# A change to a kernel

A Trainium2 kernel in raw Bass. Each change is traced through the code before it is run; then its result is given, and at the end why.

## The inputs

From the reference program:

~~~python
kernel_name = 'mk_vit_tower_cls_d2_tok_img768_r4_ee7c51'
~~~

The reference program's inputs, by name, type and shape:

~~~text
x: float32 [32, 3, 96, 96]
cls_tok: float32 [1, 1, 192]
L0_tok_ln_weight: float32 [3840]
L0_tok_ln_bias: float32 [3840]
L0_tok_proj_weight: float32 [192, 3840]
L0_tok_proj_bias: float32 [192]
L0_attn_W_qkv: float32 [192, 576]
L0_attn_b_qkv: float32 [576]
L0_ffn_ln1_g: float32 [192]
L0_ffn_ln1_b: float32 [192]
L0_ffn_qkv_w: float32 [192, 576]
L0_ffn_qkv_b: float32 [576]
L0_ffn_proj_w: float32 [192, 192]
L0_ffn_proj_b: float32 [192]
L0_ffn_ln2_g: float32 [192]
L0_ffn_ln2_b: float32 [192]
L0_ffn_gate_w: float32 [192, 8]
L0_ffn_w1: float32 [8, 192, 768]
L0_ffn_b1: float32 [8, 768]
L0_ffn_w2: float32 [8, 768, 192]
L0_ffn_b2: float32 [8, 192]
L1_attn_norm_scale: float32 [192]
L1_attn_norm_bias: float32 [192]
L1_attn_W_attn: float32 [192, 576]
L1_attn_b_attn: float32 [576]
L1_attn_W_proj: float32 [192, 192]
L1_attn_b_proj: float32 [192]
L1_attn_sinks: float32 [12]
L1_attn_rezero: float32 [1]
L1_ffn_Ws: float32 [192, 8]
L1_ffn_bs: float32 [8]
L1_ffn_W1: float32 [8, 192, 768]
L1_ffn_b1: float32 [8, 768]
L1_ffn_W2: float32 [8, 768, 192]
L1_ffn_b2: float32 [8, 192]
~~~

## The kernel

This version passes the check below. Parts that the changes do not touch are left out, as marked.

~~~python
from contextlib import ExitStack
import numpy as np
import concourse.bass as bass
from concourse import mybir
F32 = mybir.dt.float32
BF16 = mybir.dt.bfloat16
I32 = mybir.dt.int32
ALU = mybir.AluOpType
ACT = mybir.ActivationFunctionType
AX = mybir.AxisListType
B, C, IMG, PATCH = 32, 3, 96, 16
D = 192
N = (IMG // PATCH) ** 2 + 1
T = B * N
R = 3 * N
TILES = -(-T // R)
TAIL = T - (TILES - 1) * R
PAIRS = (TILES - 1) // 2
KD = 96
H, HD = 12, 16
HP = 32
# ... lines 22 to 31 left out
KT = C * len(SPOTS)
# ... lines 33 to 35 left out
EPS = 1e-5
CHUNK = 4
CHUNKS = [range(a, min(a + CHUNK, TILES)) for a in range(0, TILES, CHUNK)]
BLK = 128
PICKS = (2, 1)
# ... lines 41 to 47 stand in the diff
    def __init__(self, whole):
        self.whole, self.at = whole, 0
    def take(self, shape):
# ... lines 51 to 56 left out
def build(nc, a, out):
    with ExitStack() as ctx:
        def sb(name, shape, dt=F32):
            return ctx.enter_context(nc.sbuf_tensor(name, shape, dt))
        def pb(name, shape, dt=F32):
            return ctx.enter_context(nc.psum_tensor(name, shape, dt))
        def sem(name):
            return ctx.enter_context(nc.semaphore(name))
# ... lines 65 to 90 left out
        W = []
        for l in range(2):
            W.append(dict(
                qkv=sb(f"qkv{l}", [KD, 2, 3 * D]), bqkv=sb(f"bqkv{l}", [R, 3 * D]),
                gain=sb(f"gain{l}", [KD, 2]), shift=sb(f"shift{l}", [KD, 2]),
# ... lines 96 to 104 left out
        h = sb("h", [R, TILES, D])
        xall = sb("xall", [R, TILES, D])
        stats_all = sb("stats_all", [R, TILES, 6])
# ... lines 108 to 113 stand in the diff
        e_store = sb("e_store", [128, 2 * H * R])
        e_room, other = Room(e_store[:]), Room(e_store[:])
        e = [e_room.take([K1, HC, QUADS, R]) for _ in range(2)]
# ... lines 117 to 132 left out
        before = sb("before", [R, EXPERTS, EXPERTS])
# ... lines 134 to 151 left out
        def slots(name, shape, dt=F32):
            return [sb(f"{name}_{p}", shape, dt) for p in range(2)]
# ... lines 154 to 156 left out
        small = slots("small", [R, 16])
        stats = slots("stats", [R, 6])
        minushalf = sb("minushalf", [R, 2])
        xn = slots("xn", [R, D])
        xnT = slots("xnT", [KD, 2, R])
# ... lines 162 to 168 stand in the diff
        qkpad = slots("qkpad", [R, 2, H, HP])
        vone = slots("vone", [K1, H, HP])
        kT = slots("kT", [128, HC, K1])
        qT = slots("qT", [128, HC, R])
# ... lines 173 to 177 left out
        ps = [pb(f"ps{i}", [128, 2, 512]) for i in range(2)]
        pm = [pb(f"pm{i}", [128, 2, 512]) for i in range(2)]
        tok_in = sem("tok_in")
        rest_in = sem("rest_in")
        etok_done = sem("etok_done")
        tokrow_mm, tokrow_done, base_mm = (sem(x) for x in ("tokrow_mm", "tokrow_done", "base_mm"))
        pads_set, masks_cast = sem("pads_set"), sem("masks_cast")
        x_in = [sem(f"x_in{p}") for p in range(2)]
        def sems(names, tag=""):
# ... lines 187 to 195 stand in the diff
        w_in = [sem(f"w_in_{l}") for l in range(2)]
# ... lines 197 to 203 stand in the diff
        out_done = sem("out_done")
        xs = [nc.dram_tensor(f"xs{l}", (BLOCKS[l] * BLK, D), F32, kind="Internal").ap() for l in range(2)]
        ys = [nc.dram_tensor(f"ys{l}", (BLOCKS[l] * BLK, D), F32, kind="Internal").ap() for l in range(2)]
        backs = [16 * PICKS[0], 16 * (PICKS[0] + PICKS[1])]
        block = ctx.enter_context(nc.Block())
        def tile_of(buf, t, n):
            return buf[0:n, t, :] if isinstance(t, int) else buf[0:n, bass.ds(t, 1), :].rearrange("p o d -> p (o d)")
        def hrow(t, n):
            return tile_of(h, t, n)
        def pair(i, l=0):
            return [(0, i * 2, R, i * 2 + l * TILES), (1, i * 2 + 1, R, i * 2 + (1 + l * TILES))]
        def pair_after(i, l=0):
            return [(0, i * 2 + 2, R, i * 2 + (2 + l * TILES)), (1, i * 2 + 3, R, i * 2 + (3 + l * TILES))]
        def tail(l=0):
            return [(0, TILES - 1, TAIL, TILES - 1 + l * TILES)]
        class Steps:
            def __init__(self, eng, s):
                self.eng, self.s, self.base, self.n, self.i, self.per = eng, s, 0, 0, None, 0
            def enter(self, i, per):
                self.base, self.n, self.i, self.per = self.base + self.n, 0, i, per
            def leave(self, passes):
                assert self.n == self.per, (self.n, self.per)
                self.base, self.n, self.i = self.base + passes * self.per, 0, None
            def did(self, ins):
                ins.then_inc(self.s, 1)
                self.n += 1
                return self.n
            def after(self, n):
                v = self.base + n
                self.eng.wait_ge(self.s, v if self.i is None else self.i * self.per + v)
        def two(buf, bank, parts, n):
            return buf[0:parts, bank, 0:2 * R].rearrange("p (c n) -> p c n", c=2)[:, :, 0:n]
        def bias_bank(k):
            return [ps[0][:, 0], ps[0][:, 1], ps[1][:, 0], ps[1][:, 1], pm[0][:, 0], pm[0][:, 1]][k]
        def gatesT_bank(k):
# ... lines 239 to 245 stand in the diff
            return ps[use % 4 // 2][0:parts, use % 2, 0:QUADS * m].rearrange("p (r m) -> p r m", r=QUADS)
        def own_quadrants(bufd, r, n):
            return bufd[HP * r:HP * (r + 1), :, r, 0:n]
# ... lines 249 to 276 left out
        def _(sp):
# ... lines 278 to 282 left out
            for l in range(2):
                sp.dma_start(xs[l].rearrange("(b p) d -> p b d", p=BLK),
                             xb[:].unsqueeze(1).to_broadcast((BLK, BLOCKS[l], D))).then_inc(zero_filled, 16)
# ... lines 286 to 294 left out
            def load_block(l, b):
                at = slice(b * BLK, (b + 1) * BLK) if isinstance(b, int) else bass.ds(b * BLK, BLK)
# ... lines 297 to 299 left out
            def store_block(l, b):
                at = slice(b * BLK, (b + 1) * BLK) if isinstance(b, int) else bass.ds(b * BLK, BLK)
# ... lines 302 to 316 left out
            sp.wait_ge(A["h1_done"], TILES)
            for p in range(2):
                sp.wait_ge(x_in[p], 16 * (PAIRS + 1))
# ... lines 320 to 332 left out
        def _(act):
            def copy(dst, src):
                return nc.scalar.activation(dst, src, ACT.Copy)
            def affine(dst, src, gain, shift, n):
                for c in range(2):
                    last = nc.scalar.activation(dst[:, c, 0:n], src[:, c, 0:n], ACT.Identity,
                                                bias=shift[:, c:c + 1], scale=gain[:, c:c + 1])
                return last
            def tokens(tiles):
                for p, t, n, _ in tiles:
                    act.wait_ge(A["tok_turned"], t + 1)
                    copy(yT[p][:, 0:4, 0:n], ps[p][0:TP, 0, 0:4 * R].rearrange("p (c n) -> p c n", c=4)[:, :, 0:n]
                         ).then_inc(A["tok_evac_act"], 1)
                for p, t, n, _ in tiles:
                    act.wait_ge(A["weighted"], t + 1)
                    nc.scalar.activation(zin[p][0:n], zin[p][0:n], ACT.Square,
                                         accum_out=small[p][0:n, 7:8]).then_inc(A["squared"], 1)
# ... lines 350 to 368 stand in the diff
                        last = copy(own_quadrants(kTd[p], r, n), three(pm[p], 0, n)[HP * r:HP * (r + 1)])
                    last.then_inc(s["kTd_act"], 1)
                for p, t, n, k in tiles:
                    act.wait_ge(s["kTd_dve"], k + 1)
                    copy(kT[p][:, :, 0:n], three(pm[p], 0, n)).then_inc(s["kT_done"], 1)
# ... lines 374 to 378 left out
                for p, t, n, k in tiles:
                    for c in range(HC):
                        act.wait_ge(s["scoreT_mm"], k * HC + (c + 1))
                        nc.scalar.activation(e[p][0:n + l, c, :, 0:n], score_bank(6 + 3 * p + c, n + l, n), ACT.Exp,
                                             scale=HD ** -0.5).then_inc(s["exp_done"], 1)
# ... lines 384 to 392 stand in the diff
                    act.wait_ge(L["turned2"], k + 1)
                    if t >= 2:
                        act.wait_ge(L["logit_mm"], k - 1)
# ... lines 396 to 400 left out
                    last.then_inc(L["xnT2_done"], 1)
# ... lines 402 to 411 left out
                load_pixels(p, p)
            act.wait_ge(rest_in, REST_IN)
            tokens(pair(0))
# ... lines 415 to 431 stand in the diff
            heads_attention(1, tail(1))
            route(1)
            experts(1)
        @block.gpsimd
        def _(pool):
# ... lines 437 to 440 left out
            nc.gpsimd.memset(means[:], 0.0).then_inc(pads_set, 1)
            nc.gpsimd.memset(minushalf[:], -0.5).then_inc(pool_step, 1)
# ... lines 443 to 447 left out
            def root(tiles, ready, done, src, dst, m=1):
                for p, t, n, k in tiles:
                    pool.wait_ge(ready, k + 1)
                    nc.gpsimd.tensor_tensor(small[p][0:n, dst:dst + m], small[p][0:n, src:src + m],
                                            minushalf[0:n, 0:m], ALU.pow).then_inc(done, 1)
            def pixels(tiles):
                for p, t, n, _ in tiles:
                    pool.wait_ge(A["centred"], t + 1)
                    nc.gpsimd.tensor_tensor(zin[p][0:n], xin[p][0:n], rootcount[0:n], ALU.mult
# ... lines 457 to 464 stand in the diff
                    for c in range(2):
                        nc.gpsimd.tensor_tensor(
                            rot2[p][0:n, :, c::2], qk[p][0:n, :, 1 - c::2],
                            ropesin[0:n, c::2].unsqueeze(1).to_broadcast((n, 2 * H, HD // 2)), ALU.mult
# ... lines 469 to 479 stand in the diff
                        pool.wait_ge(s["y_done"], k + 1)
# ... lines 481 to 487 stand in the diff
                all_roots(M[l]["var_known"], M[l]["roots_done"])
            def experts(l):
                m = M[l]
                pool.wait_ge(m["slots_done"], 1)
                pool.wait_ge(zero_filled, 32)
                pool.wait_ge(L["normed2"], (l + 1) * TILES)
                for t in range(TILES):
                    for j in range(PICKS[l]):
                        at = bass.IndirectOffsetOnAxis(ap=slot[0:rows(t), j, t:t + 1], axis=0)
# ... lines 497 to 499 left out
                for t in range(TILES):
                    for j in range(PICKS[l]):
                        at = bass.IndirectOffsetOnAxis(ap=slot[0:rows(t), j, t:t + 1], axis=0)
# ... lines 503 to 518 stand in the diff
            with pool.Fori(0, PAIRS - 1) as i:
                heads_attention(1, pair(i, 1), pair_after(i, 1))
            heads_attention(1, pair(PAIRS - 1, 1), tail(1))
            heads_attention(1, tail(1))
# ... lines 523 to 525 left out
        def _(dve):
            V = nc.vector
            st = Steps(dve, dve_step)
            def wait_alone(ready, value):
                dve.wait_ge(pads_set, PADS)
                dve.wait_ge(ready, value)
            def row_stats(tiles, src, ready, stats_done, done):
                at = {}
                for p, t, n, k in tiles:
                    wait_alone(ready, k + 1)
                    V.bn_stats(stats[p][0:n], src(p, t, n)).then_inc(stats_done, 1)
                for p, t, n, k in tiles:
                    wait_alone(stats_done, k + 1)
                    at[p] = st.did(V.bn_aggr(small[p][0:n, 0:2], stats[p][0:n]))
                for p, t, n, k in tiles:
                    st.after(at[p])
                    ins = V.tensor_scalar(small[p][0:n, 2:3], small[p][0:n, 1:2], EPS, None, ALU.add)
                    if done is None:
                        at[p] = st.did(ins)
                    else:
                        ins.then_inc(done, 1)
                return at
            def normalise(tiles, src, dst, ready, stats_done, var_ready, root_done, done):
                row_stats(tiles, src, ready, stats_done, var_ready)
                for p, t, n, k in tiles:
                    dve.wait_ge(root_done, k + 1)
                    V.tensor_scalar(dst[p][0:n], src(p, t, n), small[p][0:n, 0:1], small[p][0:n, 4:5],
                                    ALU.subtract, ALU.mult).then_inc(done, 1)
            def from_h(p, t, n):
                return hrow(t, n)
            def pixels(tiles, loads):
                at = {}
                for p, t, n, _ in tiles:
                    dve.wait_ge(x_in[p], loads * 16)
                    at[p] = st.did(V.tensor_tensor_reduce(zin[p][0:n], xin[p][0:n], count[0:n], 1.0 / PD, 0.0,
                                                          ALU.mult, ALU.add, small[p][0:n, 6:7]))
                for p, t, n, _ in tiles:
                    st.after(at[p])
                    V.tensor_scalar(xin[p][0:n], xin[p][0:n], small[p][0:n, 6:7], None, ALU.subtract
                                    ).then_inc(A["centred"], 1)
            def tokens_turned(tiles):
                for p, t, n, _ in tiles:
                    dve.wait_ge(A["tok_turned"], t + 1)
                    V.tensor_copy(yT[p][:, 4:8, 0:n], ps[p][0:TP, 1, 0:4 * R].rearrange(
                        "p (c n) -> p c n", c=4)[:, :, 0:n]).then_inc(A["tok_evac_dve"], 1)
            def tokens(tiles):
                for p, t, n, _ in tiles:
                    dve.wait_ge(A["squared"], t + 1)
                    V.tensor_scalar(small[p][0:n, 8:9], small[p][0:n, 7:8], EPS, None, ALU.add
                                    ).then_inc(A["tok_var"], 1)
                for p, t, n, _ in tiles:
                    dve.wait_ge(A["tok_root"], t + 1)
# ... lines 578 to 585 stand in the diff
                                    pm[p][0:KD, 0, 0:4 * R].rearrange("p (c n) -> p c n", c=4)[:, :, 0:n],
                                    bqk_a[:].unsqueeze(2).to_broadcast((KD, 4, n)), ALU.add
                                    ).then_inc(A["qkv_done"], 1)
                    V.tensor_tensor(v_a[p][0:n], pm[p][0:n, 1, 0:D], bv_a[0:n], ALU.add).then_inc(A["qkv_done"], 1)
                for p, t, n, _ in tiles:
# ... lines 591 to 609 stand in the diff
                    V.memset(qkpad[p][0:n, 0, :, HD], 0.0)
# ... lines 611 to 617 stand in the diff
                s, at = L, {}
                for p, t, n, k in tiles:
                    dve.wait_ge(s["qk_added"], t + 1)
                    at[p] = st.did(V.tensor_tensor(rot[p][0:n], qk[p][0:n],
                                                   ropecos[0:n].unsqueeze(1).to_broadcast((n, 2 * H, HD)), ALU.mult))
                for p, t, n, k in tiles:
                    st.after(at[p])
# ... lines 625 to 647 stand in the diff
                    V.tensor_copy(own_quadrants(kTd[p], r, n), three(pm[p], 0, n)[HP * r:HP * (r + 1)]
                                  ).then_inc(s["kTd_dve"], 1)
                    V.tensor_copy(qT[p][:, :, 0:n], three(pm[p], 1, n)).then_inc(s["qT_done"], 1)
# ... lines 651 to 656 left out
                for p, t, n, k in tiles:
                    dve.wait_ge(s["q_turned"], k + 1)
# ... lines 659 to 688 stand in the diff
                    st.after(at[t])
                    n = st.did(V.bn_aggr(means[0:rows(t), t], stats_all[0:rows(t), t]))
                st.after(n)
                V.tensor_scalar(variances[:], means[:, :, 1], EPS, None, ALU.add).then_inc(ready, 1)
            def route(l):
                m, src = M[l], xall if l == 0 else h
                dve.wait_ge(L["y_done"], (l + 1) * TILES)
                at = [st.did(V.bn_stats(stats_all[0:rows(t), t], src[0:rows(t), t])) for t in range(TILES)]
                all_variances(at, m["var_known"])
                dve.wait_ge(m["roots_done"], 1)
                if l == 0:
                    dve.wait_ge(L["h_added"], TILES)
                for t in range(TILES):
                    n = rows(t)
                    V.tensor_scalar(xall[0:n, t], src[0:n, t], means[0:n, t, 0:1], roots[0:n, t:t + 1],
                                    ALU.subtract, ALU.mult).then_inc(L["normed2"], 1)
                dve.wait_ge(L["logit_mm"], (l + 1) * TILES)
                full = TILES - 1
                for n, tiles in ((R, slice(0, full)), (TAIL, slice(full, TILES))):
                    count = tiles.stop - tiles.start
                    V.tensor_tensor(logits[0:n, tiles], pm[0][0:n, 0, 0:TILES * EXPERTS].rearrange(
                        "r (t e) -> r t e", t=TILES)[:, tiles], bs[0:n, l].unsqueeze(1).to_broadcast(
                        (n, count, EXPERTS)), ALU.add).then_inc(m["logit_done"], 1)
            def choose(l):
# ... lines 713 to 719 left out
                V.tensor_tensor(gates[:], logits[:], top[:].unsqueeze(2).to_broadcast((R, TILES, EXPERTS)),
                                ALU.subtract).then_inc(m["gates_shifted"], 1)
# ... lines 722 to 790 left out
            def experts(l):
# ... lines 792 to 802 left out
                for t in range(TILES):
                    n = rows(t)
                    V.tensor_tensor(h[0:n, t, :], bias_bank(t // 2)[0:n, t % 2 * D:(t % 2 + 1) * D], h[0:n, t, :],
                                    ALU.add).then_inc(m["bias_added"], 1)
                dve.sem_inc(m["y_evac"], Y_CREDIT)
                dve.sem_inc(y_stored[l], 16 * Y_CREDIT)
                def rows_turned(b):
                    dve.wait_ge(m["x_turned"], b + 1)
                    src = pm[0][0:KD, 0, 0:2 * BLK].rearrange("p (c n) -> p c n", c=2)
                    if l == 1:
                        V.tensor_copy(xbT[0:KD], src).then_inc(m["xbT_done"], 2)
                        return
                    for c in range(2):
                        V.tensor_scalar(xbT[0:KD, c], src[:, c], gain2[:, c:c + 1], shift2[:, c:c + 1],
                                        ALU.mult, ALU.add).then_inc(m["xbT_done"], 1)
# ... lines 818 to 832 left out
                at = []
                for t in range(TILES):
                    dve.wait_ge(back_in[t], backs[l])
                    n = rows(t)
                    for j in range(PICKS[l]):
                        ins = V.scalar_tensor_tensor(h[0:n, t, :], back[0:n, j, t, :], weight[0:n, j, t:t + 1],
# ... lines 839 to 841 left out
                        else:
                            st.did(ins)
                            st.after(st.n)
                    if l == 0:
# ... lines 846 to 853 stand in the diff
            for s in range(5):
                for c in range(TC):
# ... lines 856 to 859 left out
                    ins = V.scalar_tensor_tensor(etok[:, c], wsh[:, s, c], gsh[:, s, c:c + 1], etok[:, c],
# ... lines 861 to 866 left out
            V.tensor_tensor(tokrow[:], pm[0][0:1, 0, 0:D], tokbias[:], ALU.add).then_inc(tokrow_done, 1)
# ... lines 868 to 877 left out
            def sink_key(p, n):
                st.did(V.tensor_copy(kT[p][:, :, n], sinks[:]))
                for r in range(QUADS):
                    st.did(V.tensor_copy(kTd[p][HP * r:HP * (r + 1), :, r, n], sinks[HP * r:HP * (r + 1)]))
            pixels(pair(0), 1)
            tokens_turned(pair(0))
# ... lines 884 to 906 stand in the diff
            sink_key(0, TAIL)
            st.after(st.n)
            heads_attention(1, tail(1))
# ... lines 910 to 912 left out
        def _(pe):
            def mm(dst, lhsT, rhs, first=True, last=True):
                return nc.tensor.matmul(dst, lhsT, rhs, start=first, stop=last, skip_group_check=True)
            def turn(dst, src, n):
                return nc.tensor.transpose(dst, src, ident[0:n, 0:n])
            def turn_pixels(tiles):
                for p, t, n, _ in tiles:
                    pe.wait_ge(A["centred"], t + 1)
                    for c in range(TC):
                        last = turn(ps[p][0:TP, c // 4, c % 4 * R:c % 4 * R + n],
                                    xin[p][0:n, c * TP:(c + 1) * TP], n)
                    last.then_inc(A["tok_turned"], 1)
            def tokens(tiles):
                for p, t, n, _ in tiles:
                    pe.wait_ge(A["tok_evac_act"], t + 1)
                    pe.wait_ge(A["tok_evac_dve"], t + 1)
                    for c in range(TC):
                        last = mm(ps[p][0:n, 0, 0:D], yT[p][:, c, 0:n], etok[:, c], c == 0, c == TC - 1)
                    last.then_inc(A["tok_mm"], 1)
            def turn_rows(tiles, banks, ready, done):
                for p, t, n, k in tiles:
                    pe.wait_ge(ready, k + 1)
# ... lines 935 to 953 stand in the diff
                    for j in range(4):
                        for c in range(2):
                            mm(pm[p][0:KD, 0, j * R:j * R + n], w_a[:, c, j * KD:(j + 1) * KD], xnT[p][:, c, 0:n],
                               c == 0, c == 1)
# ... lines 958 to 980 stand in the diff
                        last = turn(pm[p][:, bank, c * R:c * R + n], src[:, c], n)
                    return last
                for p, t, n, k in tiles:
                    pe.wait_ge(s["qk_done"], k + 1)
                    pe.wait_ge(s["v_done"], k + 1)
                    turn_heads(p, n, 1, 0)
                    turn_heads(p, n, 0, 1).then_inc(s["qk_turned"], 1)
                for p, t, n, k in tiles:
                    pe.wait_ge(s["kTd_act"], k + 1)
                    pe.wait_ge(s["qT_done"], k + 1)
# ... lines 991 to 999 left out
                for p, t, n, k in tiles:
                    pe.wait_ge(s["kT_done"], k + 1)
# ... lines 1002 to 1009 left out
                for p, t, n, k in tiles:
                    for c in range(HC):
                        pe.wait_ge(s["exp_done"], k * HC + (c + 1))
                        for r in range(QUADS):
# ... lines 1014 to 1039 stand in the diff
                        last = mm(pm[p][0:n, 0, 0:D], oT[p][:, c, 0:n], w["proj"][:, c], c == 0, c == HC - 1)
                    last.then_inc(s["proj_mm"], 1)
            def route(l):
                def turn_tile(t):
                    k, n = t + l * TILES, rows(t)
                    pe.wait_ge(L["normed2"], k + 1)
                    if t >= 4:
                        pe.wait_ge(L["xnT2_done"], k - 3)
                    for c in range(2):
                        last = turn(two_of_bank(t, n)[:, c], xall[0:n, t, c * KD:(c + 1) * KD], n)
                    last.then_inc(L["turned2"], 1)
                turn_tile(0)
                turn_tile(1)
                for t in range(TILES):
# ... lines 1054 to 1056 left out
                    pe.wait_ge(L["xnT2_done"], k + 1)
# ... lines 1058 to 1060 left out
                    last.then_inc(L["logit_mm"], 1)
            def experts(l):
# ... lines 1063 to 1079 left out
                for t in range(TILES):
                    mm(bias_bank(t // 2)[0:rows(t), t % 2 * D:(t % 2 + 1) * D], gatesT[:, t * R:t * R + rows(t)],
                       W[l]["b2"][:]).then_inc(m["bias_mm"], 1)
# ... lines 1083 to 1135 left out
            mm(pm[0][0:R, 1, 0:D], roles[:, 1, :], clsrow[:], False, True).then_inc(base_mm, 1)
            pe.wait_ge(etok_done, TC)
            pe.wait_ge(pads_set, PADS)
            pe.wait_ge(rest_in, REST_IN)
            pe.wait_ge(masks_cast, 3)
# ... lines 1141 to 1155 stand in the diff
            heads_attention(1, pair(PAIRS - 1, 1), tail(1))
            heads_attention(1, tail(1))
            route(1)
            experts(1)
def constants():
# ... lines 1161 to 1175 left out
    vone = np.zeros((K1, H, HP), np.float32)
# ... lines 1177 to 1215 left out
def laid_out(x):
# ... lines 1217 to 1223 left out
    tokens = np.concatenate([np.zeros((B, 1, KT), np.float32), spots], axis=1).reshape(T, KT)
    tokens = np.pad(tokens, ((0, 2 * (PAIRS + 1) * R - T), (0, 0)))
# ... lines 1226 to 1271 left out
~~~

## The check

Each version is built for the chip and then run in the instruction-level simulator with its race detector on. The run must end, and the outputs must be finite and agree with the reference within bounds. A version can fail by a data race, a semaphore race, a deadlock, NaN or inf, wrong values, a read of memory that it has not written, or a refusal by the build. The simulator fills memory that was never written with NaN and refuses most reads of bytes that still belong to an earlier tile. The race detector takes semaphore waits and drains, with what follows from them, as order. Queue order serves between TensorE's matmuls and transposes, except in the row-tile case below; on another engine it does not order a compute instruction's write after an earlier compute instruction's read, whatever the distance. It also counts as data races, when nothing orders them, two engines on one PSUM bank and 32-partition quadrant, reads included; two matmuls from different row tiles of one tiling mode into one bank and quadrant; and two Pool instructions in which different Q7 cores both read or both write the same 16 partitions, the cores being counted from each operand's start partition. A wait on an engine's compute instruction covers its earlier compute instructions. Most reads of SBUF or PSUM bytes last written under another tensor's name are refused, padding included.

## Change 1, to the kernel above

~~~diff
--- before.py
+++ after.py
@@ -41,7 +41,7 @@
 BLOCKS = [(k * T - EXPERTS) // BLK + EXPERTS for k in PICKS]
 FILLS = -(-T // BLK)
 HALF = FF // 2
-PER_PASS = (8, 2)
+PER_PASS = (4, 0, 2)
 def rows(t):
     return TAIL if t == TILES - 1 else R
 class Room:
@@ -108,6 +108,8 @@
         means = sb("means", [R, TILES, 2])
         variances = sb("variances", [R, TILES])
         roots = sb("roots", [R, TILES])
+        variances_x = sb("variances_x", [R, TILES])
+        roots_x = sb("roots_x", [R, TILES])
         logits = sb("logits", [R, TILES, EXPERTS])
         gates = sb("gates", [R, TILES, EXPERTS])
         earlier = sb("earlier", [R, EXPERTS, EXPERTS])
@@ -162,7 +164,6 @@
         qkT_a = [x.take([KD, 4, R]) for x in rooms0]
         v_a = [x.take([R, D]) for x in rooms0]
         sT_a = [x.take([R, R]) for x in rooms0]
-        x1 = slots("x1", [R, D])
         qk = [x.take([R, 2 * H, HD]) for x in rooms1]
         rot = [x.take([R, 2 * H, HD]) for x in rooms1]
         rot2 = [x.take([R, 2 * H, HD]) for x in rooms1]
@@ -187,9 +188,9 @@
             return {n: sem(n + tag) for n in names.split()}
         A = sems("centred weighted squared tok_var tok_root stats_done var_ready root_done tok_turned tok_evac_act tok_evac_dve tok_mm h0_done normed turned "
                  "xnT_done qkv_mm qkv_done score_mm score_done out_mm h1_done", "_a")
-        L = sems("stats_done var_ready root_done normed turned xnT_done qkv_mm qk_added swapped qk_done v_done qk_turned kTd_act kTd_dve qT_done kT_done "
+        L = sems("normed turned xnT_done qkv_mm qk_added swapped qk_done v_done qk_turned kTd_act kTd_dve qT_done kT_done "
                   "score_mm max_done q_turned qTd_act qTd_dve scoreT_mm exp_done pv_mm oTs_done "
-                  "sums_mm inverted spread_mm oT_done proj_mm x1_done y_done normed2 turned2 xnT2_done logit_mm h_added", "_l")
+                  "sums_mm inverted spread_mm oT_done proj_mm y_done normed2 turned2 xnT2_done logit_mm h_added", "_l")
         M = [sems("var_known roots_done logit_done gates_shifted gates_exp gates_done gatesT_mm gatesT_done bias_mm bias_added keep_done slots_mm "
                   "experts_found slots_done scattered x_turned xbT_done up_mm gelu_done h_turned hbT_done down_mm "
                   "y_evac h_done", f"_m{l}") for l in range(2)]
@@ -197,7 +198,7 @@
         xb_in = [sem(f"xb_in_{l}") for l in range(2)]
         y_stored = [sem(f"y_stored_{l}") for l in range(2)]
         back_in = [sem(f"back_in_{t}") for t in range(TILES)]
-        var1_known, roots1_done = sem("var1_known"), sem("roots1_done")
+        var_known, roots_done = ([sem(f"{x}{l}") for l in range(2)] for x in ("var_known", "roots_done"))
         zero_set, zero_filled = sem("zero_set"), sem("zero_filled")
         dve_step = sem("dve_step")
         pool_step = sem("pool_step")
@@ -239,7 +240,6 @@
             return [pm[1][:, 0], pm[1][:, 1], ps[1][:, 0]][k]
         def three(buf, bank, n, parts=128):
             return buf[0:parts, bank, 0:HC * R].rearrange("p (c n) -> p c n", c=HC)[:, :, 0:n]
-        front = [pm, ps]
         def two_of_bank(t, n):
             return ps[t % 4 // 2][0:KD, t % 2, 0:2 * R].rearrange("p (c n) -> p c n", c=2)[:, :, 0:n]
         def score_bank(use, parts, m):
@@ -350,19 +350,18 @@
             def load_pixels(p, t):
                 at = slice(t * R, (t + 1) * R) if isinstance(t, int) else bass.ds(t * R, R)
                 act.dma_start(xin[p][:], a["x"][at, :]).then_inc(x_in[p], 16)
-            def decay_attention(tiles):
+            def decay_attention(tiles, following=()):
                 for p, t, n, _ in tiles:
                     act.wait_ge(A["turned"], t + 1)
                     copy(xnT[p][:, :, 0:n], two(pm[p], 0, KD, n)).then_inc(A["xnT_done"], 1)
+                tokens(following)
             def project(l, tiles):
                 for p, t, n, k in tiles:
                     act.wait_ge(L["turned"], k + 1)
-                    affine(xnT[p], two(front[l][p], 0, KD, n), W[l]["gain"], W[l]["shift"], n
+                    affine(xnT[p], two(ps[p], 0, KD, n), W[l]["gain"], W[l]["shift"], n
                            ).then_inc(L["xnT_done"], 1)
             def heads_attention(l, tiles, following=()):
                 s = L
-                if l == 0:
-                    project(l, tiles)
                 for p, t, n, k in tiles:
                     act.wait_ge(s["qk_turned"], k + 1)
                     for r in range(QUADS - 1):
@@ -384,9 +383,7 @@
                 for p, t, n, k in tiles:
                     act.wait_ge(s["pv_mm"], k + 1)
                     copy(oTs[p][:, :, 0:n], three(pm[p], 0, n)).then_inc(s["oTs_done"], 1)
-                (tokens if l == 0 else project1)(following)
-            def project1(tiles):
-                project(1, tiles)
+                project(l, following)
             def route(l):
                 for t in range(TILES):
                     k, n = t + l * TILES, rows(t)
@@ -415,17 +412,19 @@
             for p in range(2):
                 load_pixels(p, p + 2)
             with act.Fori(0, PAIRS - 1) as i:
-                decay_attention(pair(i))
-                heads_attention(0, pair(i), pair_after(i))
+                decay_attention(pair(i), pair_after(i))
                 for p in range(2):
                     load_pixels(p, i * 2 + (p + 4))
-            decay_attention(pair(PAIRS - 1))
-            heads_attention(0, pair(PAIRS - 1), tail())
+            decay_attention(pair(PAIRS - 1), tail())
             decay_attention(tail())
-            heads_attention(0, tail())
+            project(0, pair(0))
+            with act.Fori(0, PAIRS - 1) as i:
+                heads_attention(0, pair(i, 0), pair_after(i, 0))
+            heads_attention(0, pair(PAIRS - 1, 0), tail(0))
+            heads_attention(0, tail(0))
             route(0)
             experts(0)
-            project1(pair(0, 1))
+            project(1, pair(0, 1))
             with act.Fori(0, PAIRS - 1) as i:
                 heads_attention(1, pair(i, 1), pair_after(i, 1))
             heads_attention(1, pair(PAIRS - 1, 1), tail(1))
@@ -457,8 +456,10 @@
                                             ).then_inc(A["weighted"], 1)
             def tokens(tiles):
                 root(tiles, A["tok_var"], A["tok_root"], 8, 9)
-            def decay_attention(tiles):
+            def decay_attention(tiles, following=()):
                 root(tiles, A["var_ready"], A["root_done"], 2, 4)
+                pixels(following)
+                tokens(following)
             def rotate(tiles):
                 for p, t, n, k in tiles:
                     pool.wait_ge(L["qk_added"], t + 1)
@@ -469,11 +470,7 @@
                         ).then_inc(L["swapped"], 1)
             def heads_attention(l, tiles, following=()):
                 s = L
-                if l == 0:
-                    root(tiles, s["var_ready"], s["root_done"], 2, 4, 2)
-                    pixels(following)
-                    tokens(following)
-                else:
+                if l == 1:
                     rotate(following)
                 if l == 0:
                     for p, t, n, k in tiles:
@@ -481,7 +478,7 @@
                         nc.gpsimd.tensor_tensor(hrow(t, n), hrow(t, n), tile_of(xall, t, n), ALU.add
                                                 ).then_inc(s["h_added"], 1)
             def all_roots(ready, done):
-                pool.wait_ge(ready, 1)
+                pool.wait_ge(ready, 2 if ready is var_known[0] else 1)
                 nc.gpsimd.tensor_tensor(roots[:], variances[:], minushalf[:, 0:1].to_broadcast((R, TILES)), ALU.pow
                                         ).then_inc(done, 1)
             def route(l):
@@ -503,16 +500,20 @@
                         nc.gpsimd.indirect_dma_start(out=back[0:rows(t), j, t, :], out_offset=None, in_=ys[l],
                                                      in_offset=at).then_inc(back_in[t], 16)
                 if l == 0:
-                    all_roots(var1_known, roots1_done)
+                    all_roots(var_known[1], roots_done[1])
             pixels(pair(0))
             tokens(pair(0))
             with pool.Fori(0, PAIRS - 1) as i:
-                decay_attention(pair(i))
-                heads_attention(0, pair(i), pair_after(i))
-            decay_attention(pair(PAIRS - 1))
-            heads_attention(0, pair(PAIRS - 1), tail())
+                decay_attention(pair(i), pair_after(i))
+            decay_attention(pair(PAIRS - 1), tail())
             decay_attention(tail())
-            heads_attention(0, tail())
+            all_roots(var_known[0], roots_done[0])
+            nc.gpsimd.tensor_tensor(roots_x[:], variances_x[:], minushalf[:, 0:1].to_broadcast((R, TILES)), ALU.pow
+                                    ).then_inc(roots_done[0], 1)
+            with pool.Fori(0, PAIRS - 1) as i:
+                heads_attention(0, pair(i, 0), pair_after(i, 0))
+            heads_attention(0, pair(PAIRS - 1, 0), tail(0))
+            heads_attention(0, tail(0))
             route(0)
             experts(0)
             rotate(pair(0, 1))
@@ -578,8 +579,9 @@
                     dve.wait_ge(A["tok_mm"], t + 1)
                     V.scalar_tensor_tensor(hrow(t, n), ps[p][0:n, 0, 0:D], small[p][0:n, 9:10], base[0:n],
                                            ALU.mult, ALU.add).then_inc(A["h0_done"], 1)
-            def decay_attention(tiles):
+            def decay_attention(tiles, following=(), loads=None):
                 normalise(tiles, from_h, xn, A["h0_done"], A["stats_done"], A["var_ready"], A["root_done"], A["normed"])
+                pixels(following, loads)
                 for p, t, n, _ in tiles:
                     dve.wait_ge(A["qkv_mm"], t + 1)
                     V.tensor_tensor(qkT_a[p][:, :, 0:n],
@@ -591,19 +593,26 @@
                     dve.wait_ge(A["score_mm"], t + 1)
                     V.tensor_tensor(sT_a[p][0:n, 0:n], pm[p][0:n, 0, 0:n], decay[0:n, 0:n], ALU.mult
                                     ).then_inc(A["score_done"], 1)
+                tokens_turned(following)
                 for p, t, n, _ in tiles:
                     dve.wait_ge(A["out_mm"], t + 1)
                     V.tensor_tensor(hrow(t, n), hrow(t, n), pm[p][0:n, 1, 0:D], ALU.add).then_inc(A["h1_done"], 1)
-            def normalise1(tiles):
+                tokens(following)
+            def column(buf, t, n):
+                return buf[0:n, t:t + 1] if isinstance(t, int) else buf[0:n, bass.ds(t, 1)]
+            def normed(l, tiles):
                 for p, t, n, k in tiles:
                     V.tensor_scalar(xn[p][0:n], hrow(t, n), tile_of(means, t, n)[:, 0:1],
-                                    roots[0:n, t:t + 1] if isinstance(t, int) else roots[0:n, bass.ds(t, 1)],
-                                    ALU.subtract, ALU.mult).then_inc(L["normed"], 1)
+                                    column(roots if l else roots_x, t, n), ALU.subtract, ALU.mult
+                                    ).then_inc(L["normed"], 1)
+                    if l == 0:
+                        V.tensor_scalar(tile_of(xall, t, n), hrow(t, n), tile_of(means, t, n)[:, 0:1],
+                                        column(roots, t, n), ALU.subtract, ALU.mult)
             def qkv_added(l, tiles):
                 s, w = L, W[l]
                 for p, t, n, k in tiles:
                     dve.wait_ge(s["qkv_mm"], k + 1)
-                    acc = front[l][p][0:n, 0, 0:2 * D].rearrange("p (h d) -> p h d", d=HD)
+                    acc = ps[p][0:n, 0, 0:2 * D].rearrange("p (h d) -> p h d", d=HD)
                     bias = w["bqkv"][0:n, 0:2 * D].rearrange("p (h d) -> p h d", d=HD)
                     dst = qkpad[p][0:n, :, :, 0:HD].rearrange("p a h d -> p (a h) d") if l == 0 else qk[p][0:n]
                     V.tensor_tensor(dst, acc, bias, ALU.add).then_inc(s["qk_done" if l == 0 else "qk_added"], 1)
@@ -611,7 +620,7 @@
                     if l == 1 and n == TAIL:
                         st.did(V.memset(vone[p][64:K1, :, 0:HD], 0.0))
                         st.after(st.n)
-                    V.tensor_tensor(vone[p][0:n, :, 0:HD], front[l][p][0:n, 1, 0:D].rearrange(
+                    V.tensor_tensor(vone[p][0:n, :, 0:HD], ps[p][0:n, 1, 0:D].rearrange(
                         "p (h d) -> p h d", d=HD), w["bqkv"][0:n, 2 * D:3 * D].rearrange("p (h d) -> p h d", d=HD),
                         ALU.add).then_inc(s["v_done"], 1)
             def rotate(tiles):
@@ -625,23 +634,8 @@
                     dve.wait_ge(s["swapped"], t * 2 + 2)
                     V.tensor_tensor(qkpad[p][0:n, :, :, 0:HD].rearrange("p a h d -> p (a h) d"),
                                     rot[p][0:n], rot2[p][0:n], ALU.add).then_inc(s["qk_done"], 1)
-            def heads_attention(l, tiles, following=(), loads=None):
-                s, w = L, W[l]
-                at = {}
-                if l == 0:
-                    at = row_stats(tiles, from_h, A["h1_done"], s["stats_done"], None)
-                    for p, t, n, k in tiles:
-                        st.after(at[p])
-                        V.scalar_tensor_tensor(small[p][0:n, 3:4], small[p][0:n, 2:3], EPS, small[p][0:n, 1:2],
-                                               ALU.mult, ALU.add).then_inc(s["var_ready"], 1)
-                    for p, t, n, k in tiles:
-                        dve.wait_ge(s["root_done"], k + 1)
-                        V.tensor_scalar(xn[p][0:n], hrow(t, n), small[p][0:n, 0:1], small[p][0:n, 5:6],
-                                        ALU.subtract, ALU.mult).then_inc(s["normed"], 1)
-                        V.tensor_scalar(x1[p][0:n], hrow(t, n), small[p][0:n, 0:1], small[p][0:n, 4:5],
-                                        ALU.subtract, ALU.mult).then_inc(s["x1_done"], 1)
-                    pixels(following, loads)
-                    qkv_added(l, tiles)
+            def heads_attention(l, tiles, following=()):
+                s = L
                 for p, t, n, k in tiles:
                     dve.wait_ge(s["qk_turned"], k + 1)
                     r = QUADS - 1
@@ -659,30 +653,24 @@
                     r = QUADS - 1
                     V.tensor_copy(own_quadrants(qTd[p], r, n), three(pm[p], 1, n)[HP * r:HP * (r + 1)]
                                   ).then_inc(s["qTd_dve"], 1)
-                if l == 1:
-                    normalise1(following)
+                normed(l, following)
                 for p, t, n, k in tiles:
                     dve.wait_ge(s["sums_mm"], k + 1)
                     V.reciprocal(inverse[p][:, 0:n], pm[p][0:H, 1, 0:n]).then_inc(s["inverted"], 1)
-                if l == 0:
-                    tokens_turned(following)
                 for p, t, n, k in tiles:
                     dve.wait_ge(s["spread_mm"], k + 1)
                     V.tensor_tensor(oT[p][:, :, 0:n], oTs[p][:, :, 0:n], three(pm[p], 1, n), ALU.mult
                                     ).then_inc(s["oT_done"], 1)
-                if l == 1:
-                    qkv_added(l, following)
+                qkv_added(l, following)
                 for p, t, n, k in tiles:
                     dve.wait_ge(s["proj_mm"], k + 1)
                     if l == 0:
-                        V.tensor_tensor(tile_of(xall, t, n), pm[p][0:n, 0, 0:D], x1[p][0:n], ALU.add
+                        V.tensor_tensor(tile_of(xall, t, n), pm[p][0:n, 0, 0:D], tile_of(xall, t, n), ALU.add
                                         ).then_inc(s["y_done"], 1)
                     else:
                         V.scalar_tensor_tensor(hrow(t, n), pm[p][0:n, 0, 0:D], rezero[0:n, 0:1], hrow(t, n),
                                                ALU.mult, ALU.add).then_inc(s["y_done"], 1)
-                if l == 0:
-                    tokens(following)
-                else:
+                if l == 1:
                     rotate(following)
             def all_variances(at, ready):
                 for t in range(TILES):
@@ -846,8 +834,8 @@
                         dve.wait_ge(m["h_done"], t + 1)
                         at.append(st.did(V.bn_stats(stats_all[0:n, t], h[0:n, t])))
                 if l == 0:
-                    all_variances(at, var1_known)
-                    dve.wait_ge(roots1_done, 1)
+                    all_variances(at, var_known[1])
+                    dve.wait_ge(roots_done[1], 1)
             V.memset(xbT[KD:KD + 1, 0], 1.0).then_inc(pads_set, 1)
             dve.wait_ge(tok_in, TOK_IN)
             at = {}
@@ -884,23 +872,35 @@
             tokens(pair(0))
             with dve.Fori(0, PAIRS - 1) as i:
                 st.enter(i, PER_PASS[0])
-                decay_attention(pair(i))
-                heads_attention(0, pair(i), pair_after(i), i + 2)
+                decay_attention(pair(i), pair_after(i), i + 2)
                 st.leave(PAIRS - 1)
-            decay_attention(pair(PAIRS - 1))
-            heads_attention(0, pair(PAIRS - 1), tail(), PAIRS + 1)
+            decay_attention(pair(PAIRS - 1), tail(), PAIRS + 1)
             decay_attention(tail())
+            dve.wait_ge(A["h1_done"], TILES)
+            at = [st.did(V.bn_stats(stats_all[0:rows(t), t], h[0:rows(t), t])) for t in range(TILES)]
+            all_variances(at, var_known[0])
+            dve.wait_ge(var_known[0], 1)
+            V.scalar_tensor_tensor(variances_x[:], variances[:], EPS, means[:, :, 1], ALU.mult, ALU.add
+                                   ).then_inc(var_known[0], 1)
+            dve.wait_ge(roots_done[0], 2)
+            normed(0, pair(0))
+            qkv_added(0, pair(0))
+            with dve.Fori(0, PAIRS - 1) as i:
+                st.enter(i, PER_PASS[1])
+                heads_attention(0, pair(i), pair_after(i))
+                st.leave(PAIRS - 1)
+            heads_attention(0, pair(PAIRS - 1), tail())
             heads_attention(0, tail())
             route(0)
             experts(0)
             for p in range(2):
                 sink_key(p, R)
             st.after(st.n)
-            normalise1(pair(0, 1))
+            normed(1, pair(0, 1))
             qkv_added(1, pair(0, 1))
             rotate(pair(0, 1))
             with dve.Fori(0, PAIRS - 1) as i:
-                st.enter(i, PER_PASS[1])
+                st.enter(i, PER_PASS[2])
                 heads_attention(1, pair(i, 1), pair_after(i, 1))
                 st.leave(PAIRS - 1)
             heads_attention(1, pair(PAIRS - 1, 1), tail(1))
@@ -935,19 +935,19 @@
                     for c in range(2):
                         last = turn(banks[p][0:KD, 0, c * R:c * R + n], xn[p][0:n, c * KD:(c + 1) * KD], n)
                     last.then_inc(done, 1)
-            def turn_normed(l, tiles):
-                turn_rows(tiles, front[l], L["normed"], L["turned"])
+            def turn_normed(tiles):
+                turn_rows(tiles, ps, L["normed"], L["turned"])
             def project(l, tiles):
                 w = W[l]
                 for p, t, n, k in tiles:
                     pe.wait_ge(L["xnT_done"], k + 1)
                     for c in range(2):
-                        mm(front[l][p][0:n, 0, 0:2 * D], xnT[p][:, c, 0:n], w["qkv"][:, c, 0:2 * D], c == 0, c == 1)
+                        mm(ps[p][0:n, 0, 0:2 * D], xnT[p][:, c, 0:n], w["qkv"][:, c, 0:2 * D], c == 0, c == 1)
                     for c in range(2):
-                        last = mm(front[l][p][0:n, 1, 0:D], xnT[p][:, c, 0:n], w["qkv"][:, c, 2 * D:3 * D],
+                        last = mm(ps[p][0:n, 1, 0:D], xnT[p][:, c, 0:n], w["qkv"][:, c, 2 * D:3 * D],
                                   c == 0, c == 1)
                     last.then_inc(L["qkv_mm"], 1)
-            def decay_attention(tiles):
+            def decay_attention(tiles, following=()):
                 turn_rows(tiles, pm, A["normed"], A["turned"])
                 for p, t, n, _ in tiles:
                     pe.wait_ge(A["xnT_done"], t + 1)
@@ -958,23 +958,23 @@
                     for c in range(2):
                         last = mm(pm[p][0:n, 1, 0:D], xnT[p][:, c, 0:n], w_a[:, c, 2 * D:3 * D], c == 0, c == 1)
                     last.then_inc(A["qkv_mm"], 1)
+                turn_pixels(following)
                 for p, t, n, _ in tiles:
                     pe.wait_ge(A["qkv_done"], t * 2 + 2)
                     for c in range(2):
                         last = mm(pm[p][0:n, 0, 0:n], qkT_a[p][:, 2 + c, 0:n], qkT_a[p][:, c, 0:n], c == 0, c == 1)
                     last.then_inc(A["score_mm"], 1)
+                tokens(following[0:1])
                 for p, t, n, _ in tiles:
                     pe.wait_ge(A["score_done"], t + 1)
                     mm(pm[p][0:n, 1, 0:D], sT_a[p][0:n, 0:n], v_a[p][0:n]).then_inc(A["out_mm"], 1)
+                tokens(following[1:])
             def chunk_scores(dst, mask, left, right):
                 if mask is not None:
                     mm(dst, identb[0:mask.shape[0], 0:dst.shape[0]], mask, True, False)
                 return mm(dst, left, right, mask is None, True)
             def heads_attention(l, tiles, following=()):
                 s, w = L, W[l]
-                if l == 0:
-                    turn_normed(l, tiles)
-                    project(l, tiles)
                 def turn_heads(p, n, which, bank):
                     src = qkpad[p][0:n, which].rearrange("p (c r) d -> p c (r d)", c=HC)
                     for c in range(HC):
@@ -1014,26 +1014,19 @@
                             last = mm(pm[p][HP * r:HP * (r + 1), 0, c * R:c * R + n],
                                       vone[p][0:n + l, QUADS * c + r], e[p][0:n + l, c, r, 0:n])
                     last.then_inc(s["pv_mm"], 1)
-                if l == 0:
-                    turn_pixels(following)
-                else:
-                    turn_normed(l, following)
+                turn_normed(following)
                 for p, t, n, k in tiles:
                     pe.wait_ge(s["oTs_done"], k + 1)
                     for c in range(HC):
                         last = mm(pm[p][0:H, 1, 0:n], pick[:, c], oTs[p][:, c, 0:n], c == 0, c == HC - 1)
                     last.then_inc(s["sums_mm"], 1)
-                if l == 1:
-                    project(l, following[0:1])
+                project(l, following[0:1])
                 for p, t, n, k in tiles:
                     pe.wait_ge(s["inverted"], k + 1)
                     for c in range(HC):
                         last = mm(three(pm[p], 1, n)[:, c], spread[:, c], inverse[p][:, 0:n])
                     last.then_inc(s["spread_mm"], 1)
-                if l == 0:
-                    tokens(following)
-                else:
-                    project(l, following[1:])
+                project(l, following[1:])
                 for p, t, n, k in tiles:
                     pe.wait_ge(s["oT_done"], k + 1)
                     for c in range(HC):
@@ -1141,15 +1134,18 @@
             turn_pixels(pair(0))
             tokens(pair(0))
             with pe.Fori(0, PAIRS - 1) as i:
-                decay_attention(pair(i))
-                heads_attention(0, pair(i), pair_after(i))
-            decay_attention(pair(PAIRS - 1))
-            heads_attention(0, pair(PAIRS - 1), tail())
+                decay_attention(pair(i), pair_after(i))
+            decay_attention(pair(PAIRS - 1), tail())
             decay_attention(tail())
-            heads_attention(0, tail())
+            turn_normed(pair(0))
+            project(0, pair(0))
+            with pe.Fori(0, PAIRS - 1) as i:
+                heads_attention(0, pair(i, 0), pair_after(i, 0))
+            heads_attention(0, pair(PAIRS - 1, 0), tail(0))
+            heads_attention(0, tail(0))
             route(0)
             experts(0)
-            turn_normed(1, pair(0, 1))
+            turn_normed(pair(0, 1))
             project(1, pair(0, 1))
             with pe.Fori(0, PAIRS - 1) as i:
                 heads_attention(1, pair(i, 1), pair_after(i, 1))
~~~

### Trace

1. The diff, hunk by hunk.
 - PER_PASS goes from (8, 2) to (4, 0, 2).
 - SBUF gains variances_x and roots_x, [R, TILES] each. x1 is dropped.
 - L loses stats_done, var_ready, root_done and x1_done. var1_known/roots1_done become the lists var_known[0..1]/roots_done[0..1].
 - `front` is dropped, so layer 0's front end moves from pm to ps.
 - ACT, Pool, DVE and PE: decay_attention takes `following` and carries the pixel/token work. A separate layer-0 heads loop follows it, pipelined as layer 1 was.
 - DVE: global statistics replace per-tile ones. normed(0) also writes xall as the residual, and y adds onto xall in place.
 - PE: turn_normed and project use ps for both layers.

2. Sizes: T = 1184, R = 111, TILES = 11, TAIL = 74, PAIRS = 5. The two new buffers take 44 bytes a partition each, and x1 gave back 2·768, so space shrinks.

3. Do the step counts hold? The decay pass has two bn_aggr and two tensor_tensor_reduce, which is 4. The layer-0 heads pass loses row_stats (2+2) and pixels (2). The old 8 was 2 + 4 + 2, so nothing remains, matching 0. Rotate keeps 2. All three assertions hold.

4. Pixel loads: two per slot come before the loop, then one per pass for i = 0..3, six in all. DVE asks for (i+2)·16: 32 at i = 0, 80 at i = 3, then 96 for the tail. ACT reloads xin[p] after `tokens(following)`, which waits for tok_turned (PE has read xin, and centred precedes it) and weighted (Pool has read xin). Ordered.

5. Can the decay pipeline stall? PE: qkv, turn_pixels (needs centred, which DVE issues before its qkv reads), scores, tokens[0:1] (needs tok_evac_dve, issued after score_done), out, tokens[1:]. DVE's h1 needs out_mm, which sits behind tokens[0:1] only, and both evacuations come before h1. DVE's tokens come last. Each wait points at something earlier, so there is no cycle. With the tail, following[1:] is empty.

6. PSUM in decay: pm serves attention and ps the tokens. The next turn_pixels writes ps after centred of the following tile, which DVE issues after its read of ps for h0. turn_rows writes pm after A["normed"], issued after the h1 reads. Both waits cover the earlier reads.

7. Do rooms0 or rooms1 overlap zin or yT, now live beside qkT_a? Their definitions are left out, so nothing rests on this.

8. Global statistics. DVE waits h1_done ≥ 11 and then runs bn_stats, bn_aggr and variances (var_known[0] = 1). It waits for 1 and writes variances_x, giving 2. Pool waits for 2 because `ready is var_known[0]`, and its two pow instructions raise roots_done[0] to 2, for which DVE waits. Both increments of var_known[0] are DVE's, and the second follows the wait for the first. Tail rows of means are zeroed by `memset(means[:], 0.0)`, so the powers stay finite. EPS·(var+EPS)+var matches the removed small column 3, and roots_x takes the place of column 5.

9. The write of xall in normed(0) carries no increment. Is its read for y ordered? DVE's later qk_done covers it, PE waits for qk_done, and DVE later waits for proj_mm. Ordered. Pool adds xall to h after y_done, which also follows DVE's reads of h.

10. normed(0, following) writes xn after DVE waited for the earlier qkv_mm, hence after PE's turn of xn. qkpad is rewritten after qk_turned and q_turned. vone is rewritten after sums_mm, which stands behind pv_mm on PE. These SBUF accesses are ordered.

11. PSUM in the layer-0 heads loop: who reads pm last in a pass, and what holds PE's next write to it? The DVE tail of a pass is now: oT, then `qkv_added(l, following)`, then `dve.wait_ge(s["proj_mm"], k + 1)` and `V.tensor_tensor(tile_of(xall, t, n), pm[p][0:n, 0, 0:D], ...)` with y_done. For l == 0, qkv_added increments qk_done itself (`"qk_done" if l == 0 else "qk_added"`), and v_done too.
 Pass i = 0, tiles 0 and 1 current, 2 and 3 following: DVE raises qk_done and v_done to 4 before it reads pm[0] bank 0 and pm[1] bank 0 for y.

12. PE's side: after `last.then_inc(s["proj_mm"], 1)` for tile 1 it enters pass i = 1, where the first instructions are `pe.wait_ge(s["qk_done"], k + 1)` and `pe.wait_ge(s["v_done"], k + 1)` with k = 2. Both semaphores already stand at 4. Then `turn_heads(p, n, 1, 0)` transposes into pm[0] bank 0, columns 0 to 3R. Nothing has told PE that DVE finished reading pm[0] bank 0 for tile 0.

13. Could another wait close it? y_done is waited for by Pool and by DVE in route, not in PE's heads code. The lines from oT_done through proj_mm to the end of PE's function are printed without one. The next pass's kTd_act, qT_done and later waits come after the transpose. PE's oT_done wait covers only DVE work up to oT, before y. Fori runs per engine, with no barrier between engines shown.

14. Does layer 1 share this? There qkv_added raises qk_added, and `rotate(following)`, after the y loop, raises qk_done, so qk_done covers the y reads. The old layer 0 ran qkv_added at the start of the next pass, after y. Only the new layer-0 order loses that cover. The Trainium skill's PSUM page says TensorE writing a bank and quadrant while VectorE reads it raises an error, with no arbitration. Here the bytes overlap as well.

15. It recurs at passes 2 and 3, at pair 4 and at the tail. The values after project(0) could be right if timing is kind, but the detector needs order, and none exists. Other places: route(0) rewrites means and roots only after y_done ≥ 11, so those are ordered.

16. Weighing: build counts, deadlock and statistics close. The unordered pair is DVE's y read of pm[p] bank 0 against PE's next turn_heads into that bank, first met between passes 0 and 1 of the layer-0 heads loop. The forecast is a data race, a PSUM bank conflict.

Verdict before the run: it fails with a data race (chance of passing: 4 in 100).

### Result

The version failed with a data race.

~~~text
PsumBankConflict: PSUM bank conflict (core 0): DVE READ(pm0) and the earlier PE WRITE(pm0) both use PSUM bank 4, partitions 0-31, and nothing orders them: the earlier instruction is PE instruction #482 and engine DVE is only synchronized with PE instructions through #476.
Prior Instruction I-2522 :  PE Matmult out=[dt.float32@pm0_set+222:[[1024, 128], [1, 111]]] in=[dt.float32@ident_set:[[128, 111], [1, 111]], dt.float32@qkpad_0_set+640:[[768, 111], [1, 128]]] start_tensor_calc=True stop_tensor_calc=True is_transpose=True tile_size=(128, 128) tile_position=(0, 0) 
Current Instruction I-1460 : DVE TensorTensor out=[dt.float32@xall_set:R[DVE_tmp_1465][[2112, 111], [1, 192]]] in=[dt.float32@pm0_set:[[1024, 111], [1, 192]], dt.float32@xall_set:R[DVE_tmp_1465][[2112, 111], [1, 192]]] op=AluOpType.add  update:S[y_done_l]++1
~~~

## Why change 1 failed

Another version passed the same check. Against the failing version:

~~~diff
--- before.py
+++ after.py
@@ -661,7 +661,6 @@
                     dve.wait_ge(s["spread_mm"], k + 1)
                     V.tensor_tensor(oT[p][:, :, 0:n], oTs[p][:, :, 0:n], three(pm[p], 1, n), ALU.mult
                                     ).then_inc(s["oT_done"], 1)
-                qkv_added(l, following)
                 for p, t, n, k in tiles:
                     dve.wait_ge(s["proj_mm"], k + 1)
                     if l == 0:
@@ -670,6 +669,7 @@
                     else:
                         V.scalar_tensor_tensor(hrow(t, n), pm[p][0:n, 0, 0:D], rezero[0:n, 0:1], hrow(t, n),
                                                ALU.mult, ALU.add).then_inc(s["y_done"], 1)
+                qkv_added(l, following)
                 if l == 1:
                     rotate(following)
             def all_variances(at, ready):
@@ -1026,12 +1026,12 @@
                     for c in range(HC):
                         last = mm(three(pm[p], 1, n)[:, c], spread[:, c], inverse[p][:, 0:n])
                     last.then_inc(s["spread_mm"], 1)
-                project(l, following[1:])
                 for p, t, n, k in tiles:
                     pe.wait_ge(s["oT_done"], k + 1)
                     for c in range(HC):
                         last = mm(pm[p][0:n, 0, 0:D], oT[p][:, c, 0:n], w["proj"][:, c], c == 0, c == HC - 1)
                     last.then_inc(s["proj_mm"], 1)
+                project(l, following[1:])
             def route(l):
                 def turn_tile(t):
                     k, n = t + l * TILES, rows(t)
~~~

In layer 0, DVE now runs `qkv_added(l, following)` before the loop that waits for `proj_mm` and reads `pm[p][0:n, 0, 0:D]`. For l == 0 `qkv_added` itself raises `qk_done` and `v_done`, so both can release PE's next pass before that read is done. PE raises `proj_mm`, passes `pe.wait_ge(s["qk_done"], k + 1)` and the `v_done` wait, and `turn_heads(p, n, 1, 0)` transposes into bank 0 of the same `pm[p]`.

The message names this pair. I-2522 reads `qkpad_0_set+640` (384 + 256: which = 1, c = 2) and writes `pm0_set+222` (2R). I-1460 is the y add into `xall`. DVE is known to follow PE only through #476; the write is #482.

The rule, that two engines on one PSUM bank and quadrant need an order, stands in the check and in the Trainium skill's PSUM page.

The repair puts `qkv_added` after the y loop, so `qk_done` covers the reads, as it did when the old layer 0 ran it at the start of the next pass. That is a cure. The later `project(l, following[1:])` on PE adds no order for this pair.

On a chip nothing orders them either: the PSUM page gives a collision error and wrong reads, and the c = 0 and c = 1 transposes overwrite the columns being read (not run).

The trace in hindsight. The forecast was right. Steps 11 to 13 decided it: `qk_done` and `v_done` are raised before the y read, and PE has no other wait before `turn_heads`. Recounted: TILES 11, TAIL 74, PAIRS 5; step counts 4, 0, 2; loads 32, 80, 96; k = 2 waits for 3 while the semaphores reach 4. Step 12 overstates one point: nothing makes both semaphores "already stand at 4" when PE arrives, since DVE raises them only after oT; the waits for 3 can still pass before the y read, which is all the argument needs. Step 7 rested on left-out lines; the passing version keeps the same decay order, so in the simulator that doubt is settled, as are the closings of steps 3 to 6 and 8 to 10, except that the repair moves `qkv_added` later in step 10's order. No second fault was named.

To carry over. When a producer is moved ahead of an engine's last PSUM read in a pipelined pass, check whether the semaphore it raises was also the only thing holding the other engine's next write to that bank until the read was done.
